# A change to a kernel

A Trainium2 kernel in raw Bass. Each change is traced through the code before it is run; then its result is given, and at the end why.

## The inputs

From the reference program:

~~~python
kernel_name = 'mk_early_fusion_d1_tok_img768_r4_2a2ab4'
~~~

The reference program's inputs, by name, type and shape:

~~~text
x: float32 [32, 3, 96, 96]
txt: float32 [32, 128, 192]
L0_tok_ln1_g: float32 [768]
L0_tok_ln1_b: float32 [768]
L0_tok_W_lin: float32 [768, 192]
L0_tok_b_lin: float32 [192]
L0_tok_ln2_g: float32 [192]
L0_tok_ln2_b: float32 [192]
L0_tok_pos_embedding: float32 [1, 37, 192]
L0_tok_cls_token: float32 [1, 1, 192]
L0_attn_Wq: float32 [192, 192]
L0_attn_bq: float32 [192]
L0_attn_Wk: float32 [192, 192]
L0_attn_bk: float32 [192]
L0_attn_Wv: float32 [192, 192]
L0_attn_bv: float32 [192]
L0_ffn_ln1_g: float32 [192]
L0_ffn_ln1_b: float32 [192]
L0_ffn_in_w: float32 [576, 192]
L0_ffn_in_b: float32 [576]
L0_ffn_out_w: float32 [192, 192]
L0_ffn_out_b: float32 [192]
L0_ffn_mlp_w1: float32 [192, 768]
L0_ffn_mlp_b1: float32 [768]
L0_ffn_mlp_w2: float32 [768, 192]
L0_ffn_mlp_b2: float32 [192]
L0_ffn_ln2_g: float32 [192]
L0_ffn_ln2_b: float32 [192]
L0_ffn_gate_w: float32 [4, 192]
L0_ffn_gate_b: float32 [4]
L0_ffn_exp_w1: float32 [4, 192, 768]
L0_ffn_exp_b1: float32 [4, 768]
L0_ffn_exp_w2: float32 [4, 768, 192]
L0_ffn_exp_b2: float32 [4, 192]
~~~

## The kernel

This version passes the check below. Parts that the changes do not touch are left out, as marked.

~~~python
from contextlib import ExitStack
import numpy as np
import concourse.bass as bass
from concourse import mybir
F32 = mybir.dt.float32
F32R = mybir.dt.float32r
ALU = mybir.AluOpType
ACT = mybir.ActivationFunctionType
AX_X = mybir.AxisListType.X
I32 = mybir.dt.int32
P = 128
B = 32
NPATCH = 36
NIMG = NPATCH + 1
NTXT = 128
S = NIMG + NTXT
SE = S + S % 2
D = 192
# ... lines 19 to 21 left out
NH = 12
HD = D // NH
NE = 4
NF = NE + 1
PAIRS = B // 2
KP = PD // P
KH = HID // P
KD = (128, 64)
# ... lines 30 to 33 left out
GT = TB * TG
GROUPS = B * S // GT
# ... lines 36 to 40 left out
RBUF = 3
# ... lines 42 to 49 left out
LIST_ROWS = NE * REGION + GT
BLOCKS = LIST_ROWS // GT
# ... lines 52 to 59 stand in the diff
    return TG if i < FULL else TG // 2
def rows_of(i):
# ... lines 62 to 65 left out
    return sum(parts_of(j) for j in range(i % 2, i + 1, 2))
# ... lines 67 to 70 left out
V_COLS = [h * HD + e for h in HEAD_IN for e in range(HD)]
SETUP_COLS = (("lnp_g", (KP,)), ("lnp_b", (KP,)), ("fg", (2,)), ("fb", (2,)), ("ln2_b", (D,)), ("wqa", (2, DA)), ("wka", (2, DA)),
              ("wqk", (2, 4, P)), ("wv", (2, D)))
CONST_COLS = (("wlin", (KP, D)), ("lin_bias", (D,)), ("g2", (D,)), ("pos0", (D,)), ("vb", (D,)), ("wva", (2, D)),
# ... lines 75 to 81 stand in the diff
def width(cols):
    return sum(int(np.prod(shape)) for _, shape in cols)
class Steps:
    def __init__(self, sem, eng):
        self.sem, self.eng, self.base, self.k = sem, eng, 0, 0
    def at(self, base):
        self.base, self.k = base, 0
    def link(self, ins):
        self.k += 1
        ins.then_inc(self.sem, 1)
        self.eng.wait_ge(self.sem, self.base + self.k)
# ... lines 93 to 95 left out
def build_program(nc, a, out):
    ctx = ExitStack()
    def sem(name):
        return ctx.enter_context(nc.semaphore(name))
    def sb(stack, name, shape, dt=F32):
        return stack.enter_context(nc.sbuf_tensor(name, shape, dt))
# ... lines 102 to 104 left out
    listd = nc.dram_tensor("expert_rows", [LIST_ROWS, RC], F32, kind="Internal").ap()
    w1d = nc.dram_tensor("expert_w1_parts", [NE, P, 4 * HID], F32, kind="Internal").ap()
    PS = ctx.enter_context(nc.psum_tensor("PS", [P, 8, 512], F32))
# ... lines 108 to 117 left out
    one = ExitStack()
# ... lines 119 to 141 left out
    head_at = sb(one, "head_at", [P, 4], mybir.dt.int32)
    own = sb(one, "own", [P, 4])
# ... lines 144 to 152 stand in the diff
    CN = sb(one, "CN", [P, 3, D])
    CNT = sb(one, "CNT", [P, 2, 3 * P])
# ... lines 155 to 159 left out
    nb = sb(one, "nb", [P, 6, 6])
# ... lines 161 to 168 left out
    for tensor, cols in ((setup_consts, SETUP_COLS), (consts, CONST_COLS)):
        at = 0
# ... lines 171 to 174 left out
    wlin = runs["wlin"].rearrange("p (k d) -> p k d", k=KP)
    wqk = runs["wqk"].rearrange("p (k m e) -> p k m e", k=2, m=4)
# ... lines 177 to 183 stand in the diff
    XPB = sb(one, "XPB", [P, 2, PD])
    XNTB = sb(one, "XNTB", [P, KP, P])
    TK = sb(one, "TK", [P, 1 + PTILES, D])
    pmv = sb(one, "pmv", [P, PTILES, 2])
# ... lines 188 to 197 left out
    XNTS = (XNT, XNTB)
# ... lines 199 to 270 left out
    X = sb(two, "X", [TB, XBUF, TG, D])
# ... lines 272 to 276 left out
    R = (R0, R1, R2)
# ... lines 278 to 302 left out
    yvar_ready = sem("yvar_ready")
# ... lines 304 to 312 left out
    pool_step = sem("pool_step")
# ... lines 314 to 340 left out
    v_ps = sem("v_ps")
    v_ready = sem("v_ready")
# ... lines 343 to 351 stand in the diff
    ctx_ps = sem("ctx_ps")
    ctx_ready = sem("ctx_ready")
# ... lines 354 to 356 left out
    x1_ready = sem("x1_ready")
# ... lines 358 to 400 left out
    def qk_bank(m):
        return (2, 7, 6, 3)[m]
    def patch_bank(t):
# ... lines 404 to 419 stand in the diff
    def prefix_bank(n):
# ... lines 421 to 428 left out
    def _(sp):
# ... lines 430 to 435 left out
        def load_tokens(i):
            for b in range(2):
                sp.dma_start(H[64 * b + 1:64 * b + NIMG, 2, :], tokd[bass.ds((2 * i + b) * NPATCH, NPATCH), :]).then_inc(txt_in, 16)
        def first_tokens():
            for b in range(2):
                sp.dma_start(H[64 * b + 1:64 * b + NIMG, 2, :], TK[NPATCH * b:NPATCH * b + NPATCH, 1, :]).then_inc(txt_in, 16)
# ... lines 442 to 505 left out
        sp.wait_ge(token_stored[1], 16 * (PTILES - 2))
# ... lines 507 to 509 left out
        def fill(n):
            for k in range(FILL):
                to = listd[bass.ds(n * FILL * GT + k * GT, GT), :].rearrange("(a p) c -> p a c", p=TB)
                sp.dma_start(to, empty[:, :, :]).then_inc(filled, 16)
        sp.wait_ge(empty_ready, 3)
# ... lines 515 to 521 stand in the diff
        x1_store(PAIRS - 4)
        h1_store(PAIRS - 2, True)
        fill(PAIRS - 3)
        def rows(t, n):
            return t[bass.ds(n * GT, GT), :].rearrange("(a p) d -> p a d", p=TB)
        x1_rows = x1d.rearrange("b s d -> (b s) d")
        def load_x(n):
            sp.dma_start(X[:, n % XBUF, :, :], rows(x1_rows, n)).then_inc(x_in[n % XBUF], 16)
        assert XBUF * GT <= (PAIRS - 3) * 2 * S
        sp.wait_ge(x1_stored, (PAIRS - 3) * 48 + 1)
# ... lines 532 to 537 left out
        sp.wait_ge(x1_stored, PAIRS * 48 + 1)
# ... lines 539 to 582 left out
    def _(pool):
# ... lines 584 to 586 left out
        def yrstd(t):
            pool.wait_ge(yvar_ready, t + 1)
            nc.gpsimd.tensor_tensor(yrs[:, t:t + 1], yve[:, t:t + 1], eps_half[:, 0:1], ALU.pow).then_inc(ypow_ready, 1)
            pool.wait_ge(ypow_ready, t + 1)
            nc.gpsimd.tensor_tensor(ynb[:, t:t + 1], yneg[:, t:t + 1], yrs[:, t:t + 1], ALU.mult).then_inc(yrstd_ready, 1)
        def patch_tokens(t):
            pool.wait_ge(ynorm_ready, t)
            y = YN[:, t % 3, :]
            nc.gpsimd.tensor_tensor(y, y, g2, ALU.mult).then_inc(yscaled_ready, 1)
# ... lines 596 to 607 left out
        nc.gpsimd.affine_select(out=ident[:, :], in_=ident[:, :], compare_op=ALU.not_equal, fill=1.0, base=0,
# ... lines 609 to 627 stand in the diff
        pool.wait_ge(empty_ready, 1)
        nc.gpsimd.iota(empty[:, :, D + NE].bitcast(I32), [[TB, TG]], base=ROWS, channel_multiplier=1).then_inc(empty_ready, 1)
        nc.gpsimd.iota(token_id[:, :, :], [[GT, GROUPS], [TB, TG]], base=0, channel_multiplier=1).then_inc(empty_ready, 1)
# ... lines 631 to 634 left out
        def residual(i, first=False):
            pool.wait_ge(u_ready, i + 1)
            if not first:
                pool.wait_ge(x1_ready, i)
# ... lines 639 to 641 left out
        def body(i, lin=True, first=False):
# ... lines 643 to 646 left out
            residual(i, first)
            if lin:
                rstd(i + 1, 5)
# ... lines 650 to 655 stand in the diff
        prstd(2)
# ... lines 657 to 687 left out
        rstd(1, 3)
# ... lines 689 to 695 stand in the diff
        nc.gpsimd.memset(euler[:, :, :], float(np.e)).then_inc(phase_done, 1)
        nc.gpsimd.memset(tri[:, :, :], 1.0).then_inc(pool_step, 1)
        pool.wait_ge(pool_step, 6)
        nc.gpsimd.affine_select(out=tri[:, :, :], in_=tri[:, :, :], compare_op=ALU.is_gt, fill=0.0, base=0,
                                pattern=[[1, LISTS], [-1, LISTS]], channel_multiplier=0).then_inc(pool_step, 1)
        nc.gpsimd.memset(earlier_f[:, :], 1.0).then_inc(pool_step, 1)
        pool.wait_ge(pool_step, 8)
        nc.gpsimd.affine_select(out=earlier_f[:, :], in_=earlier_f[:, :], compare_op=ALU.is_gt, fill=0.0, base=0,
                                pattern=[[1, TB]], channel_multiplier=-1).then_inc(pool_step, 1)
        pool.wait_ge(pool_step, 9)
        nc.gpsimd.memset(ZF[64:P, 1, :], 0.0).then_inc(pool_step, 1)
        pool.wait_ge(pool_step, 10)
# ... lines 708 to 719 left out
        nc.gpsimd.iota(plan[:, 1, :], [[GT, TILES]], base=0, channel_multiplier=0).then_inc(pool_step, 1)
# ... lines 721 to 778 left out
    def _(act):
        def copy(dst, src, scale=1.0):
            return nc.scalar.activation(dst, src, ACT.Copy, scale=scale)
        def scores_of_tokens():
            act.wait_ge(setup_ps, 2)
            copy(AT[:, 0, :], PS[:, 0, 0:DA], float(D) ** -0.5)
            copy(AT[0:65, 1, :], PS[0:65, 0, DA:2 * DA], float(D) ** -0.5).then_inc(setup_act, 1)
        def value_bias_T():
            act.wait_ge(setup_ps, 4)
            copy(vbT[:, 0, :], PS[:, 0, 0:P])
            copy(vbT[:, 1, :], PS[:, 0, P:2 * P]).then_inc(setup_act, 1)
        def transposed(dst, bank, rows, ready):
# ... lines 791 to 809 stand in the diff
            copy(fb_rep[:, 0, :], fb[:, 0:1].to_broadcast([P, P]))
            copy(fb_rep[0:64, 1, :], fb[0:64, 1:2].to_broadcast([64, P])).then_inc(bias_rows_ready, 1)
        def patch_weights(ks):
# ... lines 813 to 823 left out
        def centred(t):
            act.wait_ge(mean_ready, t + 1)
            x = XPS[t % PBUF]
            nc.scalar.activation(x[:, :], x[:, :], ACT.Identity, bias=pneg[:, t:t + 1], scale=1.0).then_inc(xn_ready, 1)
        def ynormed(t):
# ... lines 829 to 831 left out
            nc.scalar.activation(YN[:, t % 3, :], YR[:, t % 3, :], ACT.Identity, bias=ynb[:, t:t + 1],
                                 scale=yrs[:, t:t + 1]).then_inc(ynorm_ready, 1)
        def xnT(t):
# ... lines 835 to 837 left out
            to, bank = XNTS[t % 2], patch_bank(t)
            copy(to[:, 0:4, :], PS[:, bank, :].rearrange("p (k c) -> p k c", k=4))
            copy(to[:, 4:6, :], PS[:, bank + 1, 0:2 * P].rearrange("p (k c) -> p k c", k=2)).then_inc(xnT_ready, 1)
        def xaT(j):
            act.wait_ge(xaT_ps, j + 1)
            transposed(XAT, 6, 65, xaT_ready)
        def lin_y(j, m):
            act.wait_ge(lin_y_ps, j * 2 + m + 1)
            copy(YB[0:KA[m], m, :, :], PS[0:KA[m], 6 + m, 0:2 * S].rearrange("p (b q) -> p b q", b=2)).then_inc(lin_y_ready, 1)
        def lin_v(j):
            act.wait_ge(lin_v_ps, j + 1)
            copy(VL[:, 0:2, :], PS[:, 6, 0:2 * D].rearrange("p (b d) -> p b d", b=2))
            copy(VL[:, 2, :], PS[:, 7, 0:D]).then_inc(lin_v_ready, 1)
        def lin_m(j):
            act.wait_ge(lin_m_ps, j * 2 + 1)
            copy(MT[:, :, 0:S], PS[:, 6, 0:2 * S].rearrange("p (b q) -> p b q", b=2))
            act.wait_ge(lin_m_ps, j * 2 + 2)
            for b in range(2):
                own = slice(64 * b, 64 * b + NIMG)
                last = copy(MI[own, b, 0:S], PS[own, 7, 0:S])
            last.then_inc(lin_m_ready, 1)
        def zT(j):
            act.wait_ge(zT_ps, j + 1)
            copy(ZH[:, :], PS[:, 6, 0:2 * D])
            copy(ZS[0:64, :], PS[0:64, 7, 0:2 * D]).then_inc(zT_high, 1)
        def queries(j):
            for v, m in enumerate((0, 0, 2)):
                act.wait_ge(qk_ps, j * 4 + QK_ORDER.index(m) + 1)
                to = Q[:, v, :].rearrange("p (b q) -> p b q", b=2)[:, :, 0:S]
                nc.scalar.activation(to, PS[:, qk_bank(m), 0:2 * SE].rearrange("p (b q) -> p b q", b=2)[:, :, 0:S], ACT.Identity,
# ... lines 868 to 874 stand in the diff
            if f == 1:
                act.wait_ge(h1_ready, PAIRS)
            if f == 0:
                act.wait_ge(v_ready, PAIRS)
                act.wait_ge(ub_ready, PAIRS)
            act.wait_ge(raw_in[f], 64)
            for k in range(2):
                last = copy(w1_parts(f)[:, 2 * k, :], rw1[:, f, k, :])
            last.then_inc(w1hi_ready, 1)
# ... lines 884 to 933 stand in the diff
        centred(0)
# ... lines 935 to 967 left out
        queries(0)
# ... lines 969 to 975 stand in the diff
            act.wait_ge(actT_ps, n + 1)
            copy(XH[:, at, :], PS[:, 0, 0:GT])
            copy(XS[0:64, at, :], PS[0:64, 1, 0:GT]).then_inc(actT_hi, 1)
        token_high(0, 0)
        act.wait_ge(x1_ready, PAIRS)
        nc.scalar.activation(ones[:, :], ident[:, 0:TB], ACT.Copy, scale=0.0, bias=1.0).then_inc(phase_done, 1)
# ... lines 982 to 984 left out
        def scaled(k, to, n=GT):
# ... lines 986 to 999 left out
        def gelu(base, m, bias, n=GT):
# ... lines 1001 to 1023 left out
        def turn(i):
            base = (GROUPS + i + 1) * KH
# ... lines 1026 to 1030 left out
            for m in range(KH):
                gelu(base, m, b1c[:, bass.ds(e + 1, 1), m:m + 1].rearrange("p a b -> p (a b)"), rows_of(i + 1))
                if m % 2 == 0:
                    n = rows_of(i + 1)
                    act.wait_ge(gelu_ready, base + m + 1 + 2)
                    copy(GH[(i + 1) % 2][:, m, 0:n], GF[:, m % 3, 0:n]).then_inc(high_ready, 1)
# ... lines 1037 to 1042 left out
        def row_high_out(i):
# ... lines 1044 to 1047 left out
            for t in range(parts_of(i)):
                act.wait_ge(down_ps, GROUPS * TG + parts_to(i) + t + 1)
                nc.scalar.activation(YO[:, at, t, :], PS[0:TB, 4 + t, 0:D], ACT.Copy, scale=cs[:, i, t:t + 1]).then_inc(high_out, 1)
# ... lines 1051 to 1054 left out
    def _(dve):
        steps = Steps(dve_step, dve)
        tt, ts, cp = nc.vector.tensor_tensor, nc.vector.tensor_scalar, nc.vector.tensor_copy
        stt = nc.vector.scalar_tensor_tensor
        def own_masks():
# ... lines 1060 to 1065 stand in the diff
            for k in ks:
                last = ts(wpatch[:, k, :], wlin[:, k, :], lnp_g[:, k:k + 1], None, ALU.mult)
# ... lines 1068 to 1076 left out
        def pair_biases():
            dve.wait_ge(setup_ps, 3)
            dve.wait_ge(const_in, 16)
            steps.link(tt(qkb[:, :], qkb[:, :], PS[:, 1, 2 * D:2 * D + 4], ALU.add))
# ... lines 1081 to 1086 stand in the diff
            dve.wait_ge(high_weights_ready, 1)
            for k in range(2):
                for to, w in ((wqkr, wqk[:, k, :, :]), (wvr, wv[:, k, :])):
                    last = stt(to[:, 2 * k + 1], w, fg[:, k:k + 1], to[:, 2 * k].bitcast(F32), ALU.mult, ALU.subtract)
# ... lines 1091 to 1094 left out
        def stats(j, k, src, n):
# ... lines 1096 to 1101 left out
            ts(ve[:, k - 1, 0:n], mv[:, k - 1, 0:n, 1], EPS, None, ALU.add).then_inc(var_ready[k], 1)
# ... lines 1103 to 1131 left out
        def tokens(j):
            dve.wait_ge(txt_in, j * 48 + 48)
            stats(j, 3, lambda t: H[:, t, :], 3)
        def lin_in(j):
            normed(j, 3, lambda t: H[:, t, :], lambda t: XA[:, t, 0:D], 3).then_inc(xa_ready, 1)
        def lin_out(j):
# ... lines 1138 to 1140 left out
            for b in range(2):
                rows = slice(64 * b, 64 * b + 64)
# ... lines 1143 to 1151 left out
            ts(ve[:, 4, :], mv[:, 3, :, 1], 1.0 + EPS, EPS * EPS, ALU.mult, ALU.add).then_inc(var_ready[5], 1)
            ts(ve[:, 3, :], mv[:, 3, :, 1], EPS, None, ALU.add).then_inc(var_ready[4], 1)
# ... lines 1154 to 1157 left out
        def z_low(j):
            dve.wait_ge(zT_high, j + 1)
            tt(ZL[:, :], PS[:, 6, 0:2 * D], ZH[:, :].bitcast(F32), ALU.subtract)
            tt(ZS[64:P, :], PS[0:64, 7, 0:2 * D], ZS[0:64, :].bitcast(F32), ALU.subtract).then_inc(zT_ready, 1)
        def z_out(j):
            dve.wait_ge(rstd_ready[5], j + 1)
            for t in range(3):
                last = ts(Z[:, t, :], H1[:, t, :], mv[:, 3, t, 0:1], rs[:, 4, t:t + 1], ALU.subtract, ALU.mult)
            last.then_inc(z_ready, 1)
# ... lines 1167 to 1194 stand in the diff
            dve.wait_ge(ctx_ps, i * 3 + t + 1)
            src = PS[:, 3 + t, 0:NH * 32].rearrange("p (h e) -> p h e", h=NH)
            steps.link(nc.vector.reciprocal(rec[:, t, :], src[:, :, HD]))
            tt(CN[:, t, :].rearrange("p (h e) -> p h e", h=NH), src[:, :, 0:HD],
               rec[:, t, :].unsqueeze(2).to_broadcast([P, NH, HD]), ALU.mult).then_inc(ctx_ready, 1)
        def normedT(i):
            dve.wait_ge(cnT_ps, i + 1)
            cp(CNT[:, 0, :], PS[:, 0, 0:3 * P])
            cp(CNT[:, 1, :], PS[:, 1, 0:3 * P]).then_inc(cnT_ready, 1)
        def x1_out(i):
# ... lines 1205 to 1208 left out
            tt(X1[:, 2, :], PS[:, 5, 0:D], UB[:, 2, :], ALU.add).then_inc(x1_ready, 1)
        def w1_low(f):
            dve.wait_ge(w1hi_ready, W1_ORDER.index(f) + 1)
            for k in range(2):
                last = tt(w1_parts(f)[:, 2 * k + 1, :], rw1[:, f, k, :], w1_parts(f)[:, 2 * k, :].bitcast(F32), ALU.subtract)
            last.then_inc(w1lo_ready, 1)
        def w2_low(f):
            dve.wait_ge(w2hi_ready, f + 1)
# ... lines 1217 to 1250 stand in the diff
        def last_body(i):
            maxima(i, 0)
# ... lines 1253 to 1273 stand in the diff
            contexts(i, 1)
            contexts(i, 2)
            normedT(i)
            w1_low(3)
# ... lines 1278 to 1311 left out
        tokens(1)
        token_stats(8)
# ... lines 1314 to 1320 stand in the diff
        steps.at(before + (PAIRS - 3) * N_STEPS)
        body(PAIRS - 2, more=False)
        last_body(PAIRS - 1)
        x1_out(PAIRS - 1)
        steps.at(steps.base + steps.k)
        def token_low(n, at):
            dve.wait_ge(actT_hi, n + 1)
            tt(XL[:, at, :], PS[:, 0, 0:GT], XH[:, at, :].bitcast(F32), ALU.subtract)
            tt(XS[64:P, at, :], PS[0:64, 1, 0:GT], XS[0:64, at, :].bitcast(F32), ALU.subtract).then_inc(actT_ready, 1)
# ... lines 1330 to 1332 left out
        cp(pad[:, :], ident[:, 0:1]).then_inc(phase_done, 1)
# ... lines 1334 to 1340 left out
        dve.wait_ge(pool_step, 11)
# ... lines 1342 to 1353 left out
        def row_hidden(i, at, ms):
            base, n = (GROUPS + i) * KH, rows_of(i)
# ... lines 1356 to 1382 left out
        def x2_normed(n):
            to, q = R[n % RBUF], n // RBUF
# ... lines 1385 to 1584 left out
    def _(pe):
        def mm(o, l, r, start=True, stop=True):
            return nc.tensor.matmul(o, l, r, start=start, stop=stop)
        def tr(o, x, rows=P):
            return nc.tensor.transpose(o, x, ident[0:rows, 0:rows])
        def keep_running(bank, n, at=0):
            for _ in range(n):
                tr(PS[:, bank, at:at + P], ident[:, :])
# ... lines 1593 to 1613 left out
        def value_bias_T():
            pe.wait_ge(setup_dve, 1)
            tr(PS[:, 0, 0:P], vb[:, 0:P])
            tr(PS[:, 0, P:2 * P], vb[:, 64:D]).then_inc(setup_ps, 1)
# ... lines 1618 to 1623 left out
        def transpose_set(x, bank, rows, ps):
            for k in range(2):
                w = rows[k]
                o = PS[0:w, bank + k, 0:2 * D].rearrange("p (b c) -> p b c", b=2)
                for b in range(2):
                    tr(o[:, b, 0:P], x[:, b, P * k:P * k + w])
                last = tr(o[:, :, P:D], x[:, 2, P * k:P * k + w])
# ... lines 1631 to 1667 stand in the diff
                pe.wait_ge(ob_ready, 1)
# ... lines 1669 to 1673 left out
        def patch_tokens(t):
# ... lines 1675 to 1677 left out
            if t >= 2:
                pe.wait_ge(yvar_ready, t - 1)
# ... lines 1680 to 1688 left out
        def lin_y(j, core):
            pe.wait_ge(xaT_ready, j + 1)
            for m in range(2):
                for k in range(2):
                    last = mm(PS[0:KA[m], 6 + m, 0:2 * S].rearrange("p (b q) -> p b q", b=2), AT[0:KA[k], k, P * m:P * m + KA[m]],
                              XAT[0:KA[k], k, :, 0:S], k == 0, k == 1)
                last.then_inc(lin_y_ps, 1)
        def lin_v(j, part):
            pe.wait_ge(lin_y_ready, j * 2 + part + 1)
            if part == 0:
                for b in range(2):
                    for k in range(2):
                        mm(PS[:, 6, b * D:(b + 1) * D], XAT[0:KA[k], k, b, 0:P], wva[0:KA[k], k, :], k == 0, k == 1)
            else:
                for k in range(2):
                    for b in range(2):
                        last = mm(PS[64 * b:64 * b + 64, 7, 0:D], XAT[0:KA[k], k, b, P:D], wva[0:KA[k], k, :], k == 0, k == 1)
                last.then_inc(lin_v_ps, 1)
        def lin_m(j):
            pe.wait_ge(lin_v_ready, j + 1)
            for b in range(2):
                for k in range(2):
                    last = mm(PS[:, 6, b * S:(b + 1) * S], XAT[0:KA[k], k, b, 0:P], YB[0:KA[k], k, b, :], k == 0, k == 1)
            last.then_inc(lin_m_ps, 1)
            for k in range(2):
                for b in range(2):
                    last = mm(PS[64 * b:64 * b + 64, 7, 0:S], XAT[0:KA[k], k, b, P:D], YB[0:KA[k], k, b, :], k == 0, k == 1)
            last.then_inc(lin_m_ps, 1)
# ... lines 1717 to 1739 left out
        def queries_keys(j, ms):
            for m in ms:
# ... lines 1742 to 1744 left out
                cols = lambda t: t[:, :].rearrange("p (b q) -> p b q", b=2)[:, :, 0:SE]
                split_product(o, wqkr[:, :, m, :], cols, True).then_inc(qk_ps, 1)
# ... lines 1747 to 1753 left out
            last.then_inc(v_ps, 1)
# ... lines 1755 to 1773 stand in the diff
                pe.wait_ge(ctxT_ready, i * 2 + 2)
                pe.wait_ge(ctxT2_ready, i + 1)
            for c in range(3):
                last = tr(PS[:, 3 + t, P * c:P * c + P], CT[:, c, P * t:P * t + P])
# ... lines 1778 to 1784 left out
        def project(i):
            pe.wait_ge(cnT_ready, i + 1)
            for t in range(3):
                o = PS[:, 4, t * D:(t + 1) * D] if t < 2 else PS[:, 5, 0:D]
                for k in range(2):
                    last = mm(o, CNT[:, k, P * t:P * t + P], ow[:, k, :], k == 0, k == 1)
            last.then_inc(proj_ps, 1)
        def body(i, first=False):
            if first:
# ... lines 1794 to 1831 stand in the diff
            contexts(i, 1)
# ... lines 1833 to 1839 left out
        def last_body(i):
# ... lines 1841 to 1873 stand in the diff
            contexts(i, 1)
            contexts(i, 2)
            keep_running(6, 3)
# ... lines 1877 to 1916 left out
        pe.wait_ge(qk_zeroed, 1)
# ... lines 1918 to 1924 stand in the diff
            for t in range(parts):
                for k in range(2):
                    last = tr(PS[0:KD[k], k, TB * t:TB * t + TB], x[:, t, P * k:P * k + KD[k]], TB)
# ... lines 1928 to 1934 left out
        def up(s, at, w, ms, gate_of=None):
            n = rows_of(s - GROUPS)
            xh, xl, xs = XH[:, at, 0:n], XL[:, at, 0:n], XS[:, at, 0:n]
            for m in ms:
# ... lines 1939 to 1944 left out
                mm(o, w(3, m), xs, False, True).then_inc(up_ps, 1)
                if gate_of is not None and m >= KH - TG:
                    gate(gate_of, s, m - KH + TG)
        def down(s, gh, gl, w, bias, ts, prefix_of=None, gate_of=None):
            for t in ts:
                bank = PS[0:TB, 4 + t, :]
# ... lines 1951 to 2079 left out
def attention_constants(np_, v):
# ... lines 2081 to 2089 left out
    for k in range(2):
        rows, n = slice(128 * k, 128 * k + KD[k]), KD[k]
        for name, w, bias in (("wqa", "Wq", "bq"), ("wka", "Wk", "bk")):
            c[name][0:n, k, 0:D], c[name][0:n, k, D] = v[w][rows], v[bias][rows]
        c["wva"][0:n, k] = v["WvT"][rows]
        for at in range(0, 128, n):
            to = slice(at, at + n)
# ... lines 2097 to 2103 left out
def position_rows(np_, v):
    rows = np_.zeros((128, 1 + PTILES, D), np_.float32)
# ... lines 2106 to 2136 left out
~~~

## The check

Each version is built for the chip and then run in the instruction-level simulator with its race detector on. The run must end, and the outputs must be finite and agree with the reference within bounds. A version can fail by a data race, a semaphore race, a deadlock, NaN or inf, wrong values, a read of memory that it has not written, or a refusal by the build. The simulator fills memory that was never written with NaN and refuses most reads of bytes that still belong to an earlier tile.

## Change 1, to the kernel above

~~~diff
--- before.py
+++ after.py
@@ -52,8 +52,9 @@
 FILL = 3
 assert BLOCKS % FILL == 0 and BLOCKS // FILL == PAIRS - 1
 FILLED = 16 * (BLOCKS + 1)
-PXW = NTXT + 64 + S
-TILE_OF = (0, 2, 1)
+TILE_OF = (2, 0, 1)
+KEYS_OF = (0, 2, 1)
+SLOT = (1, 0, 2)
 HEAD_SCALE = float(HD) ** -0.5
 W1_ORDER = (1, 2, 0, 3, 4)
 def parts_of(i):
@@ -75,7 +76,6 @@
               ("ob", (D,)), ("qkb", (4,)))
 SETUP_FIRST = 2 * KP + 4 + D
 CONST_FIRST = KP * D + D
-ON_ACT = (1, 3, 5, 7, 9, 11, 13, 15, 17)
 PTILES = B * NPATCH // P
 assert PTILES * P == B * NPATCH
 PBUF = 4
@@ -144,9 +144,15 @@
     qb = sb(one, "qb", [P, 6])
     Q = sb(one, "Q", [P, 3, 2 * D])
     sb(one, "spare_one", [P, 3 * 2 * D - 4 * P])
-    K = sb(one, "K", [P, 2, 2, NIMG + S])
+    sb(one, "spare_keys", [P, 2 * 2 * (NIMG + S)])
     VX = sb(one, "VX", [P, 2, 2, NH, 32])
-    PX = sb(one, "PX", [P, 2, 3, PXW])
+    K = sb(one, "K", [P, 3, 2 * D])
+    nbx = sb(one, "nbx", [P, 3, P])
+    max_row_at = sb(one, "max_row_at", [P, 4], mybir.dt.int32)
+    max_row = sb(one, "max_row", [P, 4])
+    ks = sb(one, "ks", [P, 4])
+    kb = sb(one, "kb", [P, 4])
+    sb(one, "spare_probs", [P, 560])
     CT = sb(one, "CT", [P, 3, 3 * P])
     ow = sb(one, "ow", [P, 2, D])
     rec = sb(one, "rec", [P, 3, NH])
@@ -177,7 +183,8 @@
     wqa, wka, wv, wva = (runs[name].rearrange("p (k d) -> p k d", k=2) for name in ("wqa", "wka", "wv", "wva"))
     lnp_g, lnp_b, fg, fb, ln2_b = (runs[name] for name in ("lnp_g", "lnp_b", "fg", "fb", "ln2_b"))
     lin_bias, g2, pos0, qkb, vb, ob = (runs[name] for name in ("lin_bias", "g2", "pos0", "qkb", "vb", "ob"))
-    PT = sb(one, "PT", [P, 6, 3, 2 * D])
+    PT = sb(one, "PT", [P, 3, 4, 3 * S])
+    sb(one, "spare_pt", [P, 6 * 3 * 2 * D - 3 * 4 * 3 * S - 4])
     empty = sb(one, "empty", [TB, TG, RC])
     H1 = sb(one, "H1", [P, 3, D])
     X1 = sb(one, "X1", [P, 3, D])
@@ -343,9 +350,9 @@
     score_ps = sem("score_ps")
     max_ready = sem("max_ready")
     prob_ready = sem("prob_ready")
-    probT_ps = sem("probT_ps")
-    probT_dve_ready = sem("probT_dve_ready")
-    probT_act_ready = sem("probT_act_ready")
+    max_T_ps = sem("max_T_ps")
+    qmax_ready = sem("qmax_ready")
+    scoreT_ps = sem("scoreT_ps")
     ctxT_ps = sem("ctxT_ps")
     ctxT_ready = sem("ctxT_ready")
     ctxT2_ready = sem("ctxT2_ready")
@@ -404,16 +411,6 @@
         return 0 if t == 6 else 4
     def token_bank(t):
         return {PTILES - 2: 1, PTILES - 1: 5}.get(t, 2 + t % 2)
-    def copies_up_to(g, on_act):
-        return sum((k in ON_ACT) == on_act for k in range(g + 1))
-    def probT_views(g):
-        u, c = g // 3, g % 3
-        t, r = TILE_OF[u // 2], u % 2
-        src = PS[:, 4 + g % 2, 0:3 * P]
-        dst = PT[:, 3 * r + c, :, :]
-        if t < 2:
-            return dst[:, :, D * t:D * t + P], src.rearrange("p (h q) -> p h q", h=3)
-        return dst.rearrange("p h (b q) -> p h b q", b=2)[:, :, :, P:D], src.rearrange("p (h b q) -> p h b q", h=3, b=2)
     HALF = (range(KH // 2), range(KH // 2, KH))
     GATE_AT = 2 * D
     PREFIX_AT = GATE_AT + TG * NE
@@ -515,7 +512,7 @@
         sp.dma_start(out[ROWS:ROWS + GT, :].rearrange("(a p) d -> p a d", p=TB), empty[:, :, 0:D]).then_inc(filled, 16)
         fill(0)
         fill(PAIRS - 2)
-        with sp.Fori(1, PAIRS - 3) as i:
+        for i in range(1, PAIRS - 3):
             x1_store(i - 1)
             h1_store(i + 1, True)
             fill(i)
@@ -609,19 +606,19 @@
                                 pattern=[[-1, P]], channel_multiplier=1).then_inc(ident_ready, 1)
         nc.gpsimd.memset(eps_half[:, :], -0.5).then_inc(pool_step, 1)
         nc.gpsimd.memset(XA[:, :, D:DA], 1.0).then_inc(pool_step, 1)
+        nc.gpsimd.iota(max_row_at[:, :], [[-8, 4]], base=56, channel_multiplier=1)
         nc.gpsimd.iota(head_at[:, :], [[-HD, 4]], base=64, channel_multiplier=1).then_inc(pool_step, 1)
         for b in range(2):
             nc.gpsimd.memset(CT[:, :, 2 * P + 64 * b + NIMG:2 * P + 64 * b + 64], 1.0)
         nc.gpsimd.memset(MT[:, :, S:D], 0.0)
         nc.gpsimd.memset(MI[:, :, :], 0.0)
-        nc.gpsimd.memset(PX[:, :, :, S:NTXT + 64], 0.0).then_inc(pool_step, 1)
+        nc.gpsimd.memset(nbx[:, :, :], 0.0).then_inc(pool_step, 1)
         nc.gpsimd.memset(VX[:, 0, :, :, HD + 1:32], 0.0)
         nc.gpsimd.memset(VX[:, 0, :, :, HD:HD + 1], 1.0)
         nc.gpsimd.memset(VX[:, 1, :, :, :], 0.0).then_inc(vx_zeroed, 1)
         pool.wait_ge(vx_zeroed, 1)
-        for half in range(2):
-            own = VX[64 * half:64 * half + NIMG, 1, :, :, HD:HD + 1].rearrange("p b (g s r) e -> p (b g) s r e", s=2, r=2)
-            last = nc.gpsimd.memset(own[:, :, half], 1.0)
+        for b in range(2):
+            last = nc.gpsimd.memset(VX[64 * b:64 * b + NIMG, 1, b, :, HD:HD + 1], 1.0)
         last.then_inc(pool_step, 1)
         pool.wait_ge(pool_step, 5)
         nc.gpsimd.memset(empty[:, :, :], 0.0).then_inc(empty_ready, 1)
@@ -650,6 +647,7 @@
                 rstd(i + 1, 4)
         prstd(0)
         positions(0)
+        nc.gpsimd.memset(K[:, :, :].rearrange("p v (b q) -> p v b q", b=2)[:, :, :, S:D], 0.0)
         nc.gpsimd.memset(Q[:, :, :].rearrange("p v (b q) -> p v b q", b=2)[:, :, :, S:D], 0.0).then_inc(qk_zeroed, 1)
         prstd(1)
         yrstd(0)
@@ -689,7 +687,7 @@
         yrstd(8)
         patch_tokens(8)
         body(0, first=True)
-        with pool.Fori(1, PAIRS - 1) as i:
+        for i in range(1, PAIRS - 1):
             body(i)
         body(PAIRS - 1, lin=False)
         pool.wait_ge(x1_ready, PAIRS)
@@ -791,19 +789,9 @@
             copy(dst[:, 0, :, :], PS[:, bank, 0:2 * D].rearrange("p (b c) -> p b c", b=2))
             copy(dst[0:rows, 1, :, :], PS[0:rows, bank + 1, 0:2 * D].rearrange("p (b c) -> p b c", b=2)).then_inc(ready, 1)
         def exps(i, u):
-            act.wait_ge(max_ready, i * 6 + u + 1)
-            if u >= 2:
-                act.wait_ge(probT_ps, i * 18 + 3 * (u - 2) + 3)
-            for c in range(3):
-                for r in range(2):
-                    to = r * (NTXT + 64)
-                    last = nc.scalar.activation(PX[:, u % 2, c, to:to + S], PS[:, 2 * (u % 2) + r, c * S:(c + 1) * S], ACT.Exp,
-                                                bias=nb[:, u, 3 * r + c:3 * r + c + 1], scale=-1.0)
-            last.then_inc(prob_ready, 1)
-        def probsT(i, *gs):
-            for g in gs:
-                act.wait_ge(probT_ps, i * 18 + g + 1)
-                copy(*probT_views(g)).then_inc(probT_act_ready, 1)
+            act.wait_ge(scoreT_ps, i * 6 + u + 1)
+            h = slice(2 * (u % 2), 2 * (u % 2) + 2)
+            nc.scalar.activation(PT[:, KEYS_OF[u // 2], h, :], PS[:, h, 0:3 * S], ACT.Exp, bias=nbx[:, 0, 0:1], scale=-1.0).then_inc(prob_ready, 1)
         def bias_rows():
             act.wait_ge(setup_first_in, 16)
             copy(lnp_rep[:, :, :], lnp_b[:, :].unsqueeze(2).to_broadcast([P, KP, P]))
@@ -868,7 +856,7 @@
                                      bias=qb[:, v:v + 1], scale=own[:, v % 2:v % 2 + 1]).then_inc(q_ready, 1)
         def contextsT(i, b):
             act.wait_ge(ctxT_ps, i * 2 + b + 1)
-            src = PS[:, 2 * b, 0:2 * D].rearrange("p (c q) -> p c q", c=2)
+            src = PS[:, 4 - 4 * b, 0:2 * D].rearrange("p (c q) -> p c q", c=2)
             copy(CT[:, 0:2, P * b:P * b + P], src[:, :, 0:P])
             copy(CT[:, 0:2, 2 * P + 64 * b:2 * P + 64 * b + NIMG], src[:, :, P:S]).then_inc(ctxT_ready, 1)
         def w1_high(f):
@@ -884,50 +872,32 @@
         def w2_high(f):
             copy(w2r[:, f, :, 0:D], rw2[:, f, :, :]).then_inc(w2hi_ready, 1)
         def body(i):
+            xaT(i + 1)
+            lin_y(i + 1, 0)
+            lin_y(i + 1, 1)
+            lin_v(i + 1)
+            lin_m(i + 1)
             exps(i, 0)
             exps(i, 1)
-            probsT(i, 1)
-            xaT(i + 1)
-            probsT(i, 3)
-            lin_y(i + 1, 0)
-            lin_y(i + 1, 1)
             exps(i, 2)
-            probsT(i, 5)
-            lin_v(i + 1)
-            probsT(i, 7)
             exps(i, 3)
-            lin_m(i + 1)
-            probsT(i, 9)
             exps(i, 4)
-            probsT(i, 11)
             exps(i, 5)
-            probsT(i, 13)
-            probsT(i, 15)
-            probsT(i, 17)
             contextsT(i, 0)
             contextsT(i, 1)
             zT(i + 1)
             queries(i + 1)
         def last_body(i):
+            w1_high(1)
+            w1_high(2)
+            w1_high(0)
             exps(i, 0)
             exps(i, 1)
-            w1_high(1)
-            probsT(i, 1)
-            probsT(i, 3)
-            probsT(i, 5)
             exps(i, 2)
             exps(i, 3)
-            w1_high(2)
-            probsT(i, 7)
-            probsT(i, 9)
-            probsT(i, 11)
             exps(i, 4)
             exps(i, 5)
-            probsT(i, 13)
-            probsT(i, 15)
-            w1_high(0)
             contextsT(i, 0)
-            probsT(i, 17)
             contextsT(i, 1)
             w1_high(3)
         bias_rows()
@@ -969,7 +939,7 @@
         ynormed(7)
         ynormed(8)
         body(0)
-        with act.Fori(1, PAIRS - 1) as i:
+        for i in range(1, PAIRS - 1):
             body(i)
         last_body(PAIRS - 1)
         def token_high(n, at):
@@ -1060,6 +1030,8 @@
             dve.wait_ge(pool_step, 5)
             steps.link(ts(head_at[:, :], head_at[:, :], 31, None, ALU.bitwise_and))
             steps.link(ts(own[:, :], head_at[:, :], HD, None, ALU.is_lt))
+            steps.link(ts(max_row_at[:, :], max_row_at[:, :], 31, None, ALU.bitwise_and))
+            steps.link(ts(max_row[:, :], max_row_at[:, :], 1, None, ALU.is_lt))
         def patch_weights(ks):
             dve.wait_ge(setup_first_in, 16)
             dve.wait_ge(const_first_in, 16)
@@ -1081,6 +1053,9 @@
             tt(vb[:, :], vb[:, :], PS[:, 1, D:2 * D], ALU.add).then_inc(setup_dve, 1)
             ts(qb[:, 0:2], own[:, 0:2], qkb[:, 0:1], None, ALU.mult)
             ts(qb[:, 2:3], own[:, 0:1], qkb[:, 2:3], None, ALU.mult)
+            steps.link(ts(ks[:, :], max_row[:, :], HEAD_SCALE, -HEAD_SCALE, ALU.mult, ALU.add))
+            for at, m in ((0, 1), (1, 1), (2, 3)):
+                stt(kb[:, at:at + 1], ks[:, at:at + 1], qkb[:, m:m + 1], max_row[:, at:at + 1], ALU.mult, ALU.subtract)
             nc.vector.memset(mx[:, 0, 0:1], 0.0).then_inc(h1_stored, 1)
             nc.vector.memset(mx[:, 0, 1:2], 0.0).then_inc(x1_stored, 1)
         def weights_low():
@@ -1167,28 +1142,36 @@
         def values(j):
             dve.wait_ge(v_ps, j + 1)
             cp(VX[:, 0, :, :, 0:HD], PS[:, 6, 0:2 * D].rearrange("p (b h e) -> p b h e", b=2, h=NH))
-            for half in range(2):
-                dst = VX[64 * half:64 * half + NIMG, 1, :, :, 0:HD].rearrange("p b (g s r) e -> p (b g) s r e", s=2, r=2)[:, :, half]
-                src = PS[0:NIMG, 7, 0:2 * D].rearrange("p (g s f) -> p g s f", g=6, s=2)[:, :, half, :]
-                last = cp(dst, src.rearrange("p g (r e) -> p g r e", r=2))
+            for b in range(2):
+                last = cp(VX[64 * b:64 * b + NIMG, 1, b, :, 0:HD], PS[0:NIMG, 7, b * D:(b + 1) * D].rearrange("p (h e) -> p h e", h=NH))
             last.then_inc(v_ready, 1)
         def maxima(i, u):
             dve.wait_ge(score_ps, i * 6 + u + 1)
-            src = PS[:, 2 * (u % 2):2 * (u % 2) + 2, 0:3 * S].rearrange("p a (s k) -> p a s k", s=3)
-            nc.vector.tensor_reduce(nb[:, u, :].rearrange("p (a s) -> p a s", a=2), src, AX_X, ALU.min).then_inc(max_ready, 1)
-        def probsT(i, *gs):
-            for g in gs:
-                dve.wait_ge(probT_ps, i * 18 + g + 1)
-                cp(*probT_views(g)).then_inc(probT_dve_ready, 1)
+            a = 2 * (u % 2)
+            src = PS[:, a:a + 2, 0:3 * S].rearrange("p a (s k) -> p a s k", s=3)
+            to = nbx[:, TILE_OF[u // 2], 32 * a:32 * a + 64].rearrange("p (a s x) -> p a s x", a=2, s=4)[:, :, 1:4, 0]
+            nc.vector.tensor_reduce(to, src, AX_X, ALU.min).then_inc(max_ready, 1)
+        def queries_max(i, s):
+            dve.wait_ge(max_T_ps, i * 3 + s + 1)
+            t = TILE_OF[s]
+            for c in range(3):
+                if t < 2:
+                    q, m = Q[:, c, D * t:D * t + P], PS[:, 4 + s % 2, 0:P]
+                else:
+                    q = Q[:, c, :].rearrange("p (b q) -> p b q", b=2)[:, :, P:D]
+                    m = PS[:, 4 + s % 2, 0:P].rearrange("p (b q) -> p b q", b=2)
+                last = stt(q, m, max_row[:, SLOT[c]:SLOT[c] + 1], q, ALU.mult, ALU.add)
+            last.then_inc(qmax_ready, 1)
         def keys(j, m):
             dve.wait_ge(qk_ps, j * 4 + QK_ORDER.index(m) + 1)
-            for at, key, n in ((0, P, NIMG), (NIMG, 0, S)):
-                cols = PS[:, qk_bank(m), 0:2 * SE].rearrange("p (b q) -> p b q", b=2)[:, :, key:key + n]
-                last = ts(K[:, m // 2, :, at:at + n], cols, qkb[:, m:m + 1], -HEAD_SCALE, ALU.add, ALU.mult)
+            cols = PS[:, qk_bank(m), 0:2 * SE].rearrange("p (b q) -> p b q", b=2)[:, :, 0:S]
+            for at in ((0, 1) if m == 1 else (2,)):
+                to = K[:, at, :].rearrange("p (b q) -> p b q", b=2)[:, :, 0:S]
+                last = ts(to, cols, ks[:, at:at + 1], kb[:, at:at + 1], ALU.mult, ALU.add)
             last.then_inc(k_ready, 1)
         def contextsT(i):
             dve.wait_ge(ctxT_ps, i * 2 + 2)
-            src = PS[:, 1, 0:2 * D].rearrange("p (b q) -> p b q", b=2)
+            src = PS[:, 5, 0:2 * D].rearrange("p (b q) -> p b q", b=2)
             cp(CT[:, 2, 0:2 * P].rearrange("p (b q) -> p b q", b=2), src[:, :, 0:P])
             cp(CT[:, 2, 2 * P:3 * P].rearrange("p (b q) -> p b q", b=2)[:, :, 0:NIMG], src[:, :, P:S]).then_inc(ctxT2_ready, 1)
         def contexts(i, t):
@@ -1217,34 +1200,28 @@
             tt(w2r[:, f, :, D:2 * D], rw2[:, f, :, :], w2r[:, f, :, 0:D].bitcast(F32), ALU.subtract).then_inc(w2lo_ready, 1)
         def body(i, more=True, first=False):
             lin_in(i + 1)
+            maxima(i, 0)
+            maxima(i, 1)
             if not first:
                 x1_out(i - 1)
-            maxima(i, 0)
-            maxima(i, 1)
+            maxima(i, 2)
+            maxima(i, 3)
+            queries_max(i, 0)
             values(i)
-            probsT(i, 0)
-            maxima(i, 2)
-            probsT(i, 2)
-            maxima(i, 3)
-            probsT(i, 4)
-            probsT(i, 6)
-            probsT(i, 8)
+            queries_max(i, 1)
             maxima(i, 4)
-            probsT(i, 10)
             maxima(i, 5)
-            probsT(i, 12)
+            queries_max(i, 2)
             lin_out(i + 1)
-            probsT(i, 14)
-            probsT(i, 16)
             z_out(i + 1)
             u_out(i + 1, False)
+            if more:
+                tokens(i + 2)
             contextsT(i)
             contexts(i, 0)
             z_low(i + 1)
             contexts(i, 1)
             contexts(i, 2)
-            if more:
-                tokens(i + 2)
             normedT(i)
             keys(i + 1, 1)
             keys(i + 1, 3)
@@ -1253,21 +1230,15 @@
             maxima(i, 1)
             x1_out(i - 1)
             values(i)
-            probsT(i, 0)
-            probsT(i, 2)
             maxima(i, 2)
             maxima(i, 3)
-            probsT(i, 4)
-            w1_low(1)
-            probsT(i, 6)
-            probsT(i, 8)
+            queries_max(i, 0)
+            queries_max(i, 1)
             maxima(i, 4)
             maxima(i, 5)
+            queries_max(i, 2)
+            w1_low(1)
             w1_low(2)
-            probsT(i, 10)
-            probsT(i, 12)
-            probsT(i, 14)
-            probsT(i, 16)
             w1_low(0)
             contextsT(i)
             contexts(i, 0)
@@ -1314,7 +1285,7 @@
         body(0, first=True)
         before = steps.base + steps.k
         N_STEPS = 7
-        with dve.Fori(1, PAIRS - 2) as i:
+        for i in range(1, PAIRS - 2):
             steps.at(before + (i - 1) * N_STEPS)
             body(i)
             assert steps.k == N_STEPS, steps.k
@@ -1631,37 +1602,49 @@
             last.then_inc(ps, 1)
         def scores(i, s):
             t = TILE_OF[s]
-            if s > 0:
-                pe.wait_ge(prob_ready, i * 6 + 2 * s)
-            for c in range(3):
+            if s == 1:
+                pe.wait_ge(max_ready, i * 6 + 2)
+            if s == 2:
+                pe.wait_ge(prob_ready, i * 6 + 2)
+            for c in (1, 0, 2):
                 if s == 0:
                     pe.wait_ge(k_ready, i * 2 + 2)
                     pe.wait_ge(q_ready, i * 3 + max(c + 1, 2))
                 for g in range(4):
-                    rows = slice(32 * g, 32 * g + 32)
-                    q, k = Q[rows, c, :], K[rows, c // 2, :, (1 - g % 2) * NIMG:(1 - g % 2) * NIMG + S]
+                    rows, at = slice(32 * g, 32 * g + 32), SLOT[c] * S
                     if t < 2:
-                        last = mm(PS[:, g, c * S:c * S + S], q[:, D * t:D * t + P], k[:, t, :])
+                        last = mm(PS[:, g, at:at + S], Q[rows, c, D * t:D * t + P], K[rows, SLOT[c], D * t:D * t + S])
                     else:
                         for b in range(2):
-                            last = mm(PS[64 * b:64 * b + 64, g, c * S:c * S + S], q[:, D * b + P:D * b + D], k[:, b, :])
+                            last = mm(PS[64 * b:64 * b + 64, g, at:at + S], Q[rows, c, D * b + P:D * b + D], K[rows, SLOT[c], D * b:D * b + S])
                     if c == 2 and g % 2 == 1:
                         last.then_inc(score_ps, 1)
-        def copied(i, g):
-            if g in ON_ACT:
-                pe.wait_ge(probT_act_ready, i * len(ON_ACT) + copies_up_to(g, True))
+        def max_T(i, s, first=False):
+            pe.wait_ge(max_ready, i * 6 + 2 * s + 2)
+            if s < 2 and not first:
+                pe.wait_ge(x1_ready, i)
+            if s == 1 and first:
+                pe.wait_ge(yvar_ready, PTILES)
+            if s == 2:
+                pe.wait_ge(qmax_ready, i * 3 + 1)
+            tr(PS[:, 4 + s % 2, 0:P], nbx[:, TILE_OF[s], :]).then_inc(max_T_ps, 1)
+        def scores_T(i, s):
+            t = KEYS_OF[s]
+            if s < 2:
+                pe.wait_ge(max_ready, i * 6 + 4 + 2 * s)
             else:
-                pe.wait_ge(probT_dve_ready, i * (18 - len(ON_ACT)) + copies_up_to(g, False))
-        def transpose_probs(i, *gs):
-            for g in gs:
-                u, c = g // 3, g % 3
-                if c == 0:
-                    pe.wait_ge(prob_ready, i * 6 + u + 1)
-                if g >= 2:
-                    copied(i, g - 2)
-                for slot, col in enumerate((0, PXW - NTXT, NTXT)):
-                    last = tr(PS[:, 4 + g % 2, P * slot:P * slot + P], PX[:, u % 2, c, col:col + P])
-                last.then_inc(probT_ps, 1)
+                pe.wait_ge(prob_ready, i * 6 + 4)
+            pe.wait_ge(qmax_ready, i * 3 + min(2 + s, 3))
+            for c in (1, 0, 2):
+                for g in range(4):
+                    rows, at = slice(32 * g, 32 * g + 32), SLOT[c] * S
+                    if t < 2:
+                        last = mm(PS[:, g, at:at + S], K[rows, SLOT[c], D * t:D * t + P], Q[rows, c, D * t:D * t + S])
+                    else:
+                        for b in range(2):
+                            last = mm(PS[64 * b:64 * b + 64, g, at:at + S], K[rows, SLOT[c], D * b + P:D * b + D], Q[rows, c, D * b:D * b + S])
+                    if c == 2 and g % 2 == 1:
+                        last.then_inc(scoreT_ps, 1)
         def patches_T(t):
             pe.wait_ge(xn_ready, t + 1)
             if t == 6:
@@ -1755,19 +1738,13 @@
         def contexts_T(i, b):
             if b == 0:
                 pe.wait_ge(v_ready, i + 1)
-                for g in range(12):
-                    if all((k in ON_ACT) != (g in ON_ACT) for k in range(g + 1, 12)):
-                        copied(i, g)
+            pe.wait_ge(prob_ready, i * 6 + 4 + 2 * b)
             for c in range(3):
-                if b == 1:
-                    copied(i, 12 + c)
-                    copied(i, 15 + c)
-                bank, col = (2 * b, c * D) if c < 2 else (1, b * D)
+                bank, col = (4 - 4 * b, c * D) if c < 2 else (5, b * D)
                 for k in range(2):
                     for j in range(4):
-                        half, r = j // 2, j % 2
                         last = mm(PS[32 * j:32 * j + 32, bank, col:col + S], VX[:, k, b, 4 * c + j, :],
-                                  PT[:, 3 * r + c, half if k == 0 else 2, D * b:D * b + S], k == 0, k == 1)
+                                  PT[:, b if k == 0 else 2, j, SLOT[c] * S:SLOT[c] * S + S], k == 0, k == 1)
             last.then_inc(ctxT_ps, 1)
         def contexts(i, t):
             if t == 0:
@@ -1794,38 +1771,22 @@
                 pe.wait_ge(yvar_ready, PTILES - 1)
             scores(i, 0)
             values(i)
-            if not first:
-                pe.wait_ge(x1_ready, i)
-            transpose_probs(i, 0)
-            if first:
-                pe.wait_ge(yvar_ready, PTILES)
-            transpose_probs(i, 1)
+            scores(i, 1)
+            max_T(i, 0, first)
             tokens_T(i + 1, True)
-            transpose_probs(i, 2)
-            scores(i, 1)
-            transpose_probs(i, 3)
+            max_T(i, 1, first)
             lin_y(i + 1, True)
-            transpose_probs(i, 4)
-            transpose_probs(i, 5)
+            scores_T(i, 0)
+            scores(i, 2)
             lin_v(i + 1, 0)
             lin_v(i + 1, 1)
-            transpose_probs(i, 6)
-            transpose_probs(i, 7)
+            max_T(i, 2)
             lin_m(i + 1)
-            transpose_probs(i, 8)
-            scores(i, 2)
-            transpose_probs(i, 9)
+            scores_T(i, 1)
             lin_tokens(i + 1, 0)
-            transpose_probs(i, 10)
             lin_tokens(i + 1, 1)
-            transpose_probs(i, 11)
-            transpose_probs(i, 12)
-            transpose_probs(i, 13)
+            scores_T(i, 2)
             contexts_T(i, 0)
-            transpose_probs(i, 14)
-            transpose_probs(i, 15)
-            transpose_probs(i, 16)
-            transpose_probs(i, 17)
             contexts_T(i, 1)
             z_T(i + 1)
             contexts(i, 0)
@@ -1841,33 +1802,22 @@
             scores(i, 0)
             values(i)
             pe.wait_ge(v_ready, i + 1)
-            keep_running(6, 4)
-            pe.wait_ge(x1_ready, i)
-            transpose_probs(i, 0)
-            transpose_probs(i, 1)
-            transpose_probs(i, 2)
-            keep_running(6, 4)
+            keep_running(6, 8)
             scores(i, 1)
-            transpose_probs(i, 3)
-            transpose_probs(i, 4)
-            transpose_probs(i, 5)
-            keep_running(6, 10)
-            transpose_probs(i, 6)
-            transpose_probs(i, 7)
-            transpose_probs(i, 8)
-            keep_running(6, 4)
+            max_T(i, 0)
+            keep_running(6, 8)
+            max_T(i, 1)
+            keep_running(6, 8)
+            scores_T(i, 0)
+            keep_running(6, 8)
             scores(i, 2)
-            transpose_probs(i, 9)
-            transpose_probs(i, 10)
-            transpose_probs(i, 11)
-            keep_running(6, 10)
-            transpose_probs(i, 12)
-            transpose_probs(i, 13)
-            transpose_probs(i, 14)
+            keep_running(6, 8)
+            max_T(i, 2)
+            scores_T(i, 1)
+            keep_running(6, 8)
+            scores_T(i, 2)
             contexts_T(i, 0)
-            transpose_probs(i, 15)
-            transpose_probs(i, 16)
-            transpose_probs(i, 17)
+            keep_running(6, 8)
             contexts_T(i, 1)
             keep_running(6, 8)
             contexts(i, 0)
@@ -1918,7 +1868,7 @@
         queries_keys(0, QK_ORDER)
         patch_tokens(8)
         body(0, first=True)
-        with pe.Fori(1, PAIRS - 1) as i:
+        for i in range(1, PAIRS - 1):
             body(i)
         last_body(PAIRS - 1)
         def transpose_group(x, ps, parts=TG):
~~~

### Trace

1. Hunks in order.
 - Constants: `PXW` goes, `TILE_OF` becomes (2,0,1), and `KEYS_OF` and `SLOT` are new.
 - `ON_ACT` and the probT helpers go.
 - SBUF: `K` becomes [P,3,2D] after `spare_keys`. `nbx`, `max_row_at`, `max_row`, `ks`, `kb` replace `PX`. `PT` becomes [P,3,4,3*S].
 - Semaphores: `max_T_ps`, `qmax_ready`, `scoreT_ps` replace the three probT ones.
 - SP, Pool, ACT, DVE and PE: `Fori` becomes a Python loop.
 - Pool: a new iota, a memset of `nbx`, the `VX` ones per b, and a memset of the `K` pads.
 - ACT: `exps` reads PS banks directly into `PT`; `contextsT` uses banks 4 and 0; `body` and `last_body` are reordered.
 - DVE: `max_row`, `ks`, `kb`, a new `values`, `maxima` into `nbx`, `queries_max`, new `keys`, and a new order.
 - PE: `scores`, `max_T`, `scores_T`, `contexts_T`, and new orders.

2. Space. Old `K`+`PX`+`PT` is 808+2142+6912 = 9862 words. New: 808+1152+384+16+560+5940+968 = 9828 words. The total does not grow.

3. Is the folded maximum on a free row? `max_row_at` is p+56-8c, so masked equality with 0 gives p mod 32 = 8, 16, 24 for c = 0, 1, 2. `Q` slot c=0 owns rows 0-15 and uses SLOT 1, row 16. c=1 owns rows 16-31 and uses SLOT 0, row 8. c=2 owns rows 0-15 and uses row 24. All are outside the owned rows. `maxima` writes columns 32g+8, +16 and +24, which match after the transpose. `ks` is 0 and `kb` is -1 on the max row, elsewhere -HEAD_SCALE and its product with the bias. The recomputed product is therefore the negated score minus its minimum, and `scale=-1.0` gives a safe exponent.

4. Does the bias column of `exps` hold a value? `nbx[:, 0, 0:1]` is column 0, zeroed by `nc.gpsimd.memset(nbx[:, :, :], 0.0)`. `maxima` never writes column 0. For the pads, `Q` columns S:D are zero, so their minimum is 0 and `queries_max` adds 0 to them. `K` pads are zeroed before the `qk_zeroed` increment. The `VX` rows at pad keys are zero.

5. Operand legality of `queries_max`: `stt(q, m, max_row..., q)` has one PSUM tensor (m) and one SBUF tensor, within the limit of one PSUM tensor input that the Trainium skill's PSUM page gives. GpSimd touches only SBUF in its new lines.

6. PSUM banks on PE. `scores(i,1)` rewrites banks 0-3 after `max_ready` i*6+2, when both reductions of s=0 are done. `scores_T(i,0)` waits for `max_ready` i*6+4. `scores(i,2)` waits for `prob_ready` i*6+2. `scores_T(i,1)` waits for `max_ready` i*6+6, and `scores_T(i,2)` for `prob_ready` i*6+4. Each rewrite of banks 0-3 follows the reads before it. Bank 4 of `max_T(i,2)` follows `qmax_ready` i*3+1.

7. Can those waits be met in the queue orders? Take i=0.
 PE `body(0)` order: `scores(0,0)`, `values`, `scores(0,1)`, `max_T(0,0)`, `tokens_T(1)`, `max_T(0,1)`, `lin_y(1)`, `scores_T(0,0)`, `scores(0,2)`, `lin_v(1,0)`, `lin_v(1,1)`, `max_T(0,2)`, `lin_m(1)`.
 ACT `body(0)` order: `xaT(1)`, `lin_y(1,0)`, `lin_y(1,1)`, `lin_v(1)`, `lin_m(1)`, then `exps(0,0)`, `exps(0,1)`.

8. DVE first, to see PE reach the suspected place. `maxima(0,0)` and `(0,1)` follow `lin_in(1)`, and give `max_ready` 2. PE passes `scores(0,1)`, then DVE does `maxima` 2 and 3 for `max_ready` 4. `max_T(0,0)` lets `queries_max(0,0)` run; after `values(0)`, `max_T(0,1)` lets `queries_max(0,1)` run, and `qmax_ready` is 2. `xaT(1)` and `lin_y(1)` are served by ACT. `scores_T(0,0)` then issues and `scoreT_ps` reaches 2.

9. Next on PE is `scores(0,2)`, which begins with `pe.wait_ge(prob_ready, i * 6 + 2)`, that is 2. Who increments `prob_ready`? Only the activation in `exps`. Its count is 0 before ACT's `body(0)`, since every printed call is in a body. `exps(0,0)` stands on ACT behind `lin_v(1)`.

10. ACT `lin_v(1)` waits `act.wait_ge(lin_v_ps, j + 1)`, that is 2. `lin_v_ps` is incremented once for each j, by PE's `lin_v(j, 1)` through `last.then_inc(lin_v_ps, 1)`. Token pair 0 accounts for 1; the second comes from `lin_v(1,1)`, which stands behind `scores(0,2)` on PE. So PE waits for ACT's `exps(0,1)`, and ACT waits for PE's `lin_v(1,1)`.

11. Could either engine pass its wait? The waits are in each engine's instruction stream, and PE's documented reorder pulls only LDWEIGHTS ahead, while ACT is strict FIFO. No other printed increment of `prob_ready` or `lin_v_ps` exists. Unprinted prologue lines could only serve pair 0, as the counts are indexed by j. Even past `lin_v`, ACT's `lin_m(1)` would need PE's `lin_m(1)`, also behind `scores(0,2)` and behind `max_T(0,2)`. The cycle is closed twice. The old order had `exps(i, 0)` and `exps(i, 1)` ahead of `xaT`, so it had no such edge.

12. DVE then stops too: `maxima(0,4)` waits for `score_ps` 5, which `scores(0,2)` would supply.

13. Remaining place, the head pairing. In the old code the group of context index j was 2*(j%2)+j//2, through `PT[:, 3 * r + c, half...]` and banks 2*(u%2)+r. The new line pairs `VX[:, k, b, 4 * c + j, :]` with bank j. For j=1 and 2 the old group was 2 and 1. No hunk touches `HEAD_IN` or `attention_constants`, so probabilities of one head would meet values of another. That is a values fault, reached only if the program ended.

14. `contexts_T` timing: b=0 needs `PT` tiles 0 and 2, present at `prob_ready` +4; b=1 needs tile 1, at +6. Bank 0 is free by then.

15. Weighing. The cycle in the first body, PE at `scores(0,2)` and ACT at `lin_v(1)`, holds on every schedule and comes before any output is finished. The head pairing ranks behind it. The forecast is that the run stops in a deadlock.

Verdict before the run: it deadlocks (chance of passing: 3 in 100).

### Result

The version deadlocked.

~~~text
DeadlockException: Deadlock detected!
simulate(): machine quiescent with 60 timeline(s) still parked — deadlock:
  core 0 I-10499: parked on SemWait { wait: SyncWait { sync_type: semaphore, id: 173, ant_name: Some("prob_ready"), wait_mode: sem_ge_imm, wait_value: Some(2), wait_reg: None }, receive_overhead_ns: 29 }
  core 0 I-126: parked on SemWait { wait: SyncWait { sync_type: semaphore, id: 158, ant_name: Some("h1_ready"), wait_mode: sem_ge_imm, wait_value: Some(2), wait_reg: None }, receive_overhead_ns: 0 }
  core 0 I-1688: parked on SemWait { wait: SyncWait { sync_type: semaphore, id: 140, ant_name: Some("var_ready5"), wait_mode: sem_ge_imm, wait_value: Some(2), wait_reg: None }, receive_overhead_ns: 35 }
[cut]
~~~

## Trying a fix

Steps 9 and 10 found it: I-10499, parked on `prob_ready` at 2, matches PE's `scores(0, 2)`, behind which ACT's `lin_v(1)` gets no `lin_v_ps`. The first exponent pair must precede `lin_v`. Step 13's mispairing needs group `2 * (j % 2) + j // 2`. The message is cut.

~~~diff
--- before.py
+++ after.py
@@ -876,8 +876,8 @@
             lin_y(i + 1, 0)
             lin_y(i + 1, 1)
+            exps(i, 0)
+            exps(i, 1)
             lin_v(i + 1)
             lin_m(i + 1)
-            exps(i, 0)
-            exps(i, 1)
             exps(i, 2)
             exps(i, 3)
@@ -1745,5 +1745,5 @@
                     for j in range(4):
                         last = mm(PS[32 * j:32 * j + 32, bank, col:col + S], VX[:, k, b, 4 * c + j, :],
-                                  PT[:, b if k == 0 else 2, j, SLOT[c] * S:SLOT[c] * S + S], k == 0, k == 1)
+                                  PT[:, b if k == 0 else 2, 2 * (j % 2) + j // 2, SLOT[c] * S:SLOT[c] * S + S], k == 0, k == 1)
             last.then_inc(ctxT_ps, 1)
         def contexts(i, t):
~~~

PE issues `lin_y` and `scores_T(i, 0)` before `scores(i, 2)`, so ACT can serve `exps` 0 and 1, then `lin_v` and `lin_m`, before the remaining exponents. The group index restores the old head pairing within 0 to 3. No count or space total changes. Left-out waits, the earlier `tokens(i + 2)`, the shifted buffers and the early `w1_high` calls in `last_body` remain risks that the deadlock may have hidden; they weigh moderately. Chance of passing: 66 in 100.

The patched version passed the check.

The run confirms that the two edits together end the deadlock and give values within bounds; no run tested the `PT` index alone, and the patched version was not run on a chip. It cures the cycle. "must precede `lin_v`" holds only for PE's present order: moving PE's two `lin_v` calls and `lin_m(i + 1)` ahead of `scores(i, 2)` would also break it. Moving the `lin_v` calls alone would not, because ACT's `lin_m(i + 1)` would still wait ahead of the exponents for PE's `lin_m(i + 1)` behind `scores(i, 2)`, the second closing that step 11 names. Given up: ACT's `lin_v(i + 1)` copies now stand behind two exponents.

## Why change 1 failed

A wait can end only if the increment it needs is not queued, on the other in-order stream, behind a wait that this stream serves later. The rule comes from the code's semaphore counts. Before the change ACT ran `exps(i, 0)` and `exps(i, 1)` ahead of `xaT(i + 1)`.

Second rule: a value head must meet its own score group, which the old `3 * r + c` and `half` indexing secured.

A chip would hang too (not run): the Trainium skill's page on debugging hangs names unsatisfiable semaphore waits as a cause.

The trace in hindsight. The forecast was right. Steps 9 and 10 decided it, and the parked wait confirms the PE side. Step 11 rested on left-out prologue lines ("could only serve pair 0"); the parked wait settles this for `prob_ready`, while the ACT line stays cut. Step 13's second fault was real in the code, though `HEAD_IN` is not printed. The patched version reads `PT` at `2 * (j % 2) + j // 2`, and no run shows the wrong values. The patched version leaves the arithmetic of steps 3 and 4 as it was, and it passed.

To carry over. When work is reordered on any engine, write its instruction order beside those of the engines it exchanges semaphores with, and check, for each wait whose place or count changed or whose increment moved, that the increment it needs is not queued, directly or through a third engine, behind a wait that the waiting engine must itself serve later.
